# Graph network: spline attention, GINE MLP and two propagation layers, normalised

A Trainium2 kernel in raw Bass, and a series of changes to it. Each change is traced through the code, then its result is given.

Nodes lie on 128 partitions in 782 columns, worked in chunks of 48 columns. Edges come in groups of four 128-edge tiles, fetched and added back by indirect DMAs from GpSimd. An initial pass builds the root term and the state tables. Layer 0 runs the groups with spline weights from `hat`, and layers 1 to 3 alternate `edges` and `nodes`, scatter-adding into zeroed tables `agg`. Many edge and node buffers are overlapping cuts of one SBUF tensor `arena`, so phases must be kept apart. Counting semaphores order the engines: increments of 1 on compute engines, 16 per DMA.

## The inputs

The reference program's inputs, by name, type and shape:

~~~text
x: float32 [100000, 32]
src: int32 [50000]
dst: int32 [50000]
edge_attr_2: float32 [50000, 2]
edge_attr_32: float32 [50000, 32]
node_vec1: float32 [100000, 1]
node_vec1_n2: float32 [100000, 1]
L0_gnn_weight: float32 [25, 32, 32]
L0_gnn_root_weight: float32 [32, 32]
L0_gnn_att_weight: float32 [64]
L0_gnn_bias: float32 [32]
L1_gnn_eps: float32 [5]
L1_gnn_W1: float32 [5, 32, 32]
L1_gnn_b1: float32 [5, 32]
L1_gnn_W2: float32 [5, 32, 32]
L1_gnn_b2: float32 [5, 32]
~~~

## The kernel

This version passes the check below. Parts that the changes do not touch are left out, as marked.

~~~python
from contextlib import ExitStack
import concourse.bass as bass
from concourse import mybir
F32 = mybir.dt.float32
BF16 = mybir.dt.bfloat16
I32 = mybir.dt.int32
ALU = mybir.AluOpType
ACT = mybir.ActivationFunctionType
AX_X = mybir.AxisListType.X
P = 128
G = 4
ROW = G * P
NEG_BIG = -2.0 ** 126
SLOPE = 0.2
LN_EPS = 1e-5
DEN_EPS = 1e-16
PARTS = 3
def ds(start, size):
    return bass.ds(start, size)
def wait(eng, sem, value):
    if not (isinstance(value, int) and value <= 0):
        eng.wait_ge(sem, value)
class Chain:
    def __init__(self, eng, sem, per, first=0):
        self.eng, self.sem, self.per, self.first = eng, sem, per, first
        self.base, self.n = first, 0
    def body(self, number):
        self.base, self.n = self.first + number * self.per, 0
    def step(self, ins):
        ins.then_inc(self.sem, 1)
        self.n += 1
    def wait(self, n=None):
        self.eng.wait_ge(self.sem, self.base + (self.n if n is None else n))
def gnn_program(nc, x, src, dst, edge_attr_2, edge_attr_32, node_vec1, node_vec1_n2,
                spline_w, root_w, att_w, bias, gine_eps, gine_w1, gine_b1, gine_w2, gine_b2, out):
    N, D = x.shape
    E = src.shape[0]
    K = 5
    LAST = gine_eps.shape[0] - 1
    assert P % D == 0 and spline_w.shape[0] == K * K
    B = P // D
    COLS = -(-N // P)
    NT = COLS * P
    LASTP = N - (P - 1) * COLS
    HEAD = 112
    STEP = 3 * B
    CH = 4 * STEP
    CHUNKS = COLS // CH
    TAIL = COLS - CHUNKS * CH
    assert CHUNKS % 2 == 0 and 0 < TAIL < CH
    HALF = CHUNKS // 2
    STEPS = [list(range(0, CH, STEP)), list(range(0, TAIL, STEP))]
    NSTEP = CHUNKS * len(STEPS[0]) + len(STEPS[1])
    SLOT_USES = (HALF + 1, HALF)
    MAIN = E // P
    REST = E - MAIN * P
    TILES = -(-(MAIN + 1) // (2 * G)) * 2 * G
    NG = TILES // G
    assert TILES > MAIN + 1 - (REST == 0) and MAIN % G == 2
    TRASH = NT
    RT = NT + ROW
    SW = D + 3
    AW = D + 1
    def dram(name, rows, width):
        return nc.dram_tensor(name, (rows, width), F32).ap()
# ... lines 66 to 68 left out
    with ExitStack() as ctx:
        def sb(name, shape, dt=F32):
            return ctx.enter_context(nc.sbuf_tensor(name, shape, dt))
        def sem(name):
            return ctx.enter_context(nc.semaphore(name))
        def pair(name):
            return [sem(name + "_0"), sem(name + "_1")]
# ... lines 76 to 105 left out
        deg = hat[0][:, :, :].rearrange("p t k -> p (t k)")[:, COLS:2 * COLS]
        ci = hat[1][:, :, :].rearrange("p t k -> p (t k)")[:, 0:COLS]
        xg = [sb(f"xg{k}", [P, G, D]) for k in range(2)]
        src_at = [sb(f"src_at{k}", [P, G], I32) for k in range(2)]
        dst_at = [sb(f"dst_at{k}", [P, G], I32) for k in range(2)]
        first_at = [sb(f"first_at{k}", [P, G], I32) for k in range(2)]
        key_at = [sb(f"key_at{k}", [P, G]) for k in range(2)]
        st = [sb(f"st{k}", [P, G, SW]) for k in range(2)]
        st_new = [sb(f"st_new{k}", [P, G, SW]) for k in range(2)]
        msg = [sb(f"msg{k}", [P, G, D]) for k in range(2)]
        val = [sb(f"val{k}", [P, G, AW]) for k in range(2)]
        tmax = [sb(f"tmax{k}", [P, 2, G]) for k in range(2)]
        expo = [sb(f"expo{k}", [P, 2, G]) for k in range(2)]
        count = [sb(f"count{k}", [P, G]) for k in range(2)]
        attr = [sb(f"attr{k}", [P, G, D]) for k in range(2)]
        sums = [sb(f"sums{k}", [P, G, AW]) for k in range(2)]
        ARENA = 15168
        ZERO0 = 1048
        arena = sb("arena", [P, ARENA])
        at = [0]
        def cut(shape, start=None):
            if start is not None:
                at[0] = start
            n = 1
            for s in shape:
                n *= s
            v = arena[:, at[0]:at[0] + n]
            at[0] += n
            assert at[0] <= ARENA
            if len(shape) == 2:
                v = v.rearrange("p (a b) -> p a b", a=shape[0])
            if len(shape) == 3:
                v = v.rearrange("p (a b c) -> p a b c", a=shape[0], b=shape[1])
            return v
        same = [cut([G, ROW], 0), cut([G, ROW])]
        same16 = [cut([G * ROW // 2], k * G * ROW).bitcast(BF16).rearrange("p (a b) -> p a b", a=G) for k in range(2)]
        apart = cut([G * ROW // 2], 2 * G * ROW).bitcast(BF16).rearrange("p (a b) -> p a b", a=G)
        key_sb = cut([ROW])
        own = cut([G * P // 2]).bitcast(BF16).rearrange("p (a b) -> p a b", a=G)
        rest = cut([G, AW])
        parts = cut([G * PARTS * AW // 2]).bitcast(BF16).rearrange("p (a c w) -> p a c w", a=G, c=PARTS)
        products = cut([sum(range(1, G + 1)) * P])
        logits16 = products[:, 0:G * ROW // 2].bitcast(BF16).rearrange("p (a b) -> p a b", a=G)
        z = cut([G, K, D])
        ty = cut([G, K, D])
        zt_a = cut([ROW])
        zt_b = cut([ROW])
        lw = cut([G, D])
        assert at[0] <= ARENA - ZERO0
        ZERO = ZERO0
        zeros = cut([ZERO], ARENA - ZERO)
        node_in = [[cut([CH, SW], 0), cut([CH, SW])], [cut([CH, SW]), cut([CH, SW])]]
        y = [cut([CH, D]), cut([CH, D])]
        sq = [cut([CH, D]), cut([CH, D])]
        xT, hT, oT = ([cut([STEP * D]) for _ in range(2)] for _ in range(3))
        scratch = sb("scratch", [P, B, D])
        small = sb("small", [P, 2, 8, CH])
        psum = ctx.enter_context(nc.psum_tensor("psum", [P, 8, 512], F32))
        pool_consts = sem("pool_consts")
        cleared = sem("cleared")
        factors_cleared = sem("factors_cleared")
        pool_turns, sp_turns = sem("pool_turns"), sem("sp_turns")
        edges_in, consts_in, nodes_in, last_stored = sem("edges_in"), sem("consts_in"), sem("nodes_in"), sem("last_stored")
        setup, setup_steps = sem("setup"), sem("setup_steps")
        zeroed = sem("zeroed")
        x_in = pair("x_in")
        turned, turned_sb, mixed, unmixed = sem("turned"), sem("turned_sb"), sem("mixed"), sem("unmixed")
        rooted = sem("rooted")
        init_stored = pair("init_stored")
        e0 = sem("e0_steps")
        rows_at, keys_at, dst_rows_at = sem("rows_at"), sem("keys_at"), sem("dst_rows_at")
        x_got, st_got = pair("x_got"), pair("st_got")
        z_ready, z_turned, z_turned_sb, y_ready = sem("z_ready"), sem("z_turned"), sem("z_turned_sb"), sem("y_ready")
        y_used, t_ready, t_row, max_ready = sem("y_used"), sem("t_ready"), sem("t_row"), sem("max_ready")
        key_row, apart_ready, same_ready = sem("key_row"), sem("apart_ready"), sem("same_ready")
        expo_in, expo_out, val_ready, sum_ready, st_ready = (sem("expo_in"), sem("expo_out"), sem("val_ready"),
                                                             sem("sum_ready"), sem("st_ready"))
        key_copied, own_ready, count_ready = sem("key_copied"), sem("own_ready"), sem("count_ready")
        first_ready = sem("first_ready")
        st_sent = pair("st_sent")
        ge = [None] + [sem(f"e{l}_steps") for l in (1, 2, 3)]
        g_rows_at, g_keys_at, g_firsts_at = sem("g_rows_at"), sem("g_keys_at"), sem("g_firsts_at")
        g_got, attr_in = pair("g_got"), pair("attr_in")
# ... lines 189 to 203 left out
        def table(t, width):
            return t[0:NT, :].rearrange("(p c) w -> p (c w)", p=P)
# ... lines 206 to 212 left out
        def bank(b, width=512):
            return psum[:, b, 0:width]
# ... lines 215 to 218 left out
        def cols(i, s):
            return (2 * i + s) * CH
        def chunks(eng, body):
            body(0, 0, CH)
            body(0, 1, CH)
            with eng.Fori(1, HALF - 1) as i:
                body(i, 0, CH)
                body(i, 1, CH)
            body(HALF - 1, 0, CH)
            body(HALF - 1, 1, CH)
            body(HALF, 0, TAIL)
# ... lines 230 to 249 left out
        def steps_left(lag):
            for m in range(len(STEPS[1]) - lag, len(STEPS[1])):
                number = CHUNKS * len(STEPS[0]) + m
                yield (number, m % 2, STEPS[1][m], TAIL) if m >= 0 else (number, m % 2, STEPS[0][m], CH)
        def groups(eng, body):
            body(0, 0)
            body(0, 1)
            with eng.Fori(1, NG // 2 - 2) as i:
                body(i, 0)
                body(i, 1)
            for i in (NG // 2 - 2, NG // 2 - 1):
                body(i, 0)
                body(i, 1)
        def is_last(i, k, ahead):
            return isinstance(i, int) and 2 * i + k + ahead >= NG
        def after_zeroing(eng):
            eng.wait_ge(zeroed, 16 * 3)
        def after_initial(eng):
            for s in range(2):
                eng.wait_ge(init_stored[s], 32 * SLOT_USES[s] + 32 * (1 - s))
        def after_states(eng):
            for k in range(2):
                eng.wait_ge(st_sent[k], 16 * G * (NG // 2))
        def after_nodes(eng, l):
            for s in range(2):
                eng.wait_ge(x_stored[s], 16 * SLOT_USES[s] * (l + 1))
        def after_edges(eng, l):
            for k in range(2):
                eng.wait_ge(agg_sent[k], 16 * G * (NG // 2) * l)
        def loaded(l, i, s):
            if l == 0:
                return 32 * (i + 1)
            return 32 * SLOT_USES[s] + 16 * ((l - 1) * SLOT_USES[s] + i + 1)
        def last_cols(i, s):
            return max(0, min(CH, LASTP - (2 * i + s) * CH)) if isinstance(i, int) else CH
# ... lines 285 to 289 left out
        def in_layer(l, i, s):
            return l * (CHUNKS + 1) + 2 * i + s
        def attr_loaded(i, k):
            return 16 * (i + 1) + 16 * is_last(i, k, 1)
        E0_STEPS = 12
        N_STEPS = (10, 2, 3, 3)
        block = ctx.enter_context(nc.Block())
        @block.sync
        def _(sp):
# ... lines 299 to 303 left out
            sp.dma_start(attr2[:, 0:MAIN, :].rearrange("p t a -> p (t a)"),
                         edge_attr_2[0:MAIN * P, :].rearrange("(p t) a -> p (t a)", p=P)).then_inc(edges_in, 16)
            sp.dma_start(attr2[0:REST, MAIN, :], edge_attr_2[MAIN * P:E, :]).then_inc(edges_in, 16)
            def const(to, of):
                sp.dma_start(to, of).then_inc(consts_in, 16)
            for j in range(B):
                const(root[j * D:(j + 1) * D, j * D:(j + 1) * D], root_w)
# ... lines 311 to 366 left out
            def load_nodes(l):
                def body(i, s, n):
                    if l == 1:
                        wait(sp, m_h, 2 * i + s - 1)
                    else:
                        wait(sp, n_centred, in_layer(l, i, s) - 1)
                    if l == 0:
                        c = cols(i, s) * SW
                        for t in range(2):
                            sp.dma_start(node_in[s][t][:, 0:n, :].rearrange("p c w -> p (c w)"),
                                         table(state[t], SW)[:, ds(c, n * SW)]).then_inc(n_in[s], 16)
                    else:
                        w = AW if l == 1 else D
                        sp.dma_start(node_in[s][0].rearrange("p c w -> p (c w)")[:, 0:n * w],
                                     table(agg[l], w)[:, ds(cols(i, s) * w, n * w)]).then_inc(n_in[s], 16)
                return body
            def store_nodes(l, i, s, n):
                c = cols(i, s) * D
                if l == 2:
                    sp.wait_ge(n_weighted, 2 * i + s + 1)
                    sp.dma_start(table(xt[3], D)[:, ds(c, n * D)],
                                 node_in[s][1].rearrange("p c w -> p (c w)")[:, 0:n * D]).then_inc(x_stored[s], 16)
                    return
                sp.wait_ge(n_done, in_layer(l, i, s) + 1)
                if l < 3:
                    sp.dma_start(table(xt[l + 1], D)[:, ds(c, n * D)], xs_flat[:, ds(c, n * D)]).then_inc(x_stored[s], 16)
                else:
                    sp.dma_start(out_head[:, ds(c, n * D)], xs_flat[0:HEAD, ds(c, n * D)]).then_inc(out_stored[s], 16)
                    sp.dma_start(out_mid[:, ds(c, n * D)], xs_flat[HEAD:P - 1, ds(c, n * D)]).then_inc(out_stored[s], 16)
            def nodes(l):
                load = load_nodes(l)
                for i in range(2):
                    for s in range(2):
                        load(i, s, CH)
                with sp.Fori(2, HALF) as i:
                    for s in range(2):
                        load(i, s, CH)
                        store_nodes(l, i - 2, s, CH)
                load(HALF, 0, TAIL)
                for i in (HALF - 2, HALF - 1):
                    for s in range(2):
                        store_nodes(l, i, s, CH)
                store_nodes(l, HALF, 0, TAIL)
            after_initial(sp)
            for t in agg[1:]:
                per = RT // P * t.shape[1]
                piece = max(n for n in range(1, ZERO + 1) if per % n == 0)
                sp.dma_start(t.rearrange("(p c) w -> p (c w)", p=P).rearrange("p (a b) -> p a b", b=piece),
                             zeros[:, 0:piece].unsqueeze(1).to_broadcast([P, per // piece, piece])).then_inc(zeroed, 16)
            after_states(sp)
            nodes(0)
            sp.wait_ge(factors_cleared, 1)
            for v, to in ((node_vec1, cj), (node_vec1_n2, ci)):
                for a, b in ((0, HEAD), (HEAD, P - 1)):
                    sp.dma_start(to[a:b, :], v[a * COLS:b * COLS, :].rearrange("(p c) a -> p (c a)", p=b - a)).then_inc(nodes_in, 16)
                sp.dma_start(to[P - 1:P, 0:LASTP], v[(P - 1) * COLS:N, :].rearrange("(p c) a -> p (c a)", p=1)).then_inc(nodes_in, 16)
            groups(sp, load_attr)
            for l in (1, 2, 3):
                after_edges(sp, l)
                nodes(l)
            sp.dma_start(out_last, xs_flat[P - 1:P, 0:LASTP * D]).then_inc(last_stored, 16)
            for s in range(2):
                sp.wait_ge(out_stored[s], 32 * SLOT_USES[s])
            sp.wait_ge(last_stored, 16)
        @block.gpsimd
        def _(pool):
            nc.gpsimd.memset(ident[:, :], 0.0)
            nc.gpsimd.memset(earlier[:, :], 1.0).then_inc(pool_consts, 1)
            nc.gpsimd.iota(spare_i[:, :], [[P, G]], base=TRASH, channel_multiplier=1)
            pool.wait_ge(pool_consts, 1)
            nc.gpsimd.affine_select(out=ident[:, :], in_=ident[:, :], compare_op=ALU.not_equal, fill=1.0,
                                    base=0, pattern=[[-1, P]], channel_multiplier=1)
            nc.gpsimd.affine_select(out=earlier[:, ROW - P:ROW], in_=earlier[:, ROW - P:ROW], compare_op=ALU.is_gt,
                                    fill=0.0, base=0, pattern=[[-1, P]], channel_multiplier=1)
            nc.gpsimd.affine_select(out=key_sb[:, 0:P], in_=earlier[:, 0:P], compare_op=ALU.is_gt,
                                    fill=0.0, base=0, pattern=[[1, P]], channel_multiplier=-1).then_inc(pool_consts, 1)
            def gather(to, of, rows, done):
                pool.sem_inc(pool_turns, 1)
                for t in range(G):
                    nc.gpsimd.indirect_dma_start(to[:, t, :], None, of, bass.IndirectOffsetOnAxis(rows[:, t:t + 1], 0),
                                                 bounds_check=of.shape[0] - 1, oob_is_err=True).then_inc(done, 16)
            def scatter(to, rows, of, done, **add):
                pool.sem_inc(pool_turns, 1)
                for t in range(G):
                    nc.gpsimd.indirect_dma_start(to, bass.IndirectOffsetOnAxis(rows[:, t:t + 1], 0), of[:, t, :], None,
                                                 bounds_check=RT - 1, oob_is_err=True, **add).then_inc(done, 16)
            def gather_x(k):
                gather(xg[k], xt[0], dst_at[k], x_got[k])
            def send_states(i, k):
                pool.wait_ge(st_ready, 2 * i + k + 1)
                pool.wait_ge(first_ready, 2 * i + k + 1)
                scatter(state[k], first_at[k], st_new[k], st_sent[k])
            def body0(i, k):
                pool.wait_ge(rows_at, 2 * i + k + 1)
                wait(pool, st_sent[k], 16 * G * i)
                gather(st[k], state[k], src_at[k], st_got[k])
                if not (isinstance(i, int) and 2 * i + k == 0):
                    send_states(i - 1 + k, 1 - k)
                for ahead in (2, 3) if isinstance(i, int) and 2 * i + k == 0 else (3,):
                    if not is_last(i, k, ahead):
                        pool.wait_ge(dst_rows_at, 2 * i + k + ahead + 1)
                        pool.wait_ge(z_ready, 2 * i + k + ahead - 1)
                        gather_x((k + ahead) % 2)
            for k in range(2):
                pool.wait_ge(dst_rows_at, k + 1)
                gather_x(k)
            after_initial(pool)
            groups(pool, body0)
            send_states(NG // 2 - 1, 1)
            def nodes(l):
                def flat(t, n):
                    return t.rearrange("p c w -> p (c w)")[:, 0:n * D].rearrange("p (c w) -> p c w", w=D)
                def factor(f, n):
                    return f.unsqueeze(2).to_broadcast([P, n, D])
                def scale(i, s, n):
                    if l == 0:
                        pool.wait_ge(n_share, 2 * i + s + 1)
                        v, f = node_in[s][1][:, 0:n, 2:2 + D], small[:, s, 3, 0:n]
                    else:
                        pool.wait_ge(n_in[s], loaded(l, i, s))
                        v, f = flat(node_in[s][0], n), (deg if l == 2 else ci)[:, ds(cols(i, s), n)]
                    ins = nc.gpsimd.tensor_tensor(v, v, factor(f, n), ALU.mult)
                    if l == 0:
                        ins.then_inc(n_shared, 1)
                        pool.wait_ge(n_shared, 2 * i + s + 1)
                        pool.sem_inc(pool_turns, 1)
                        ins = nc.gpsimd.tensor_tensor(v, v, xs[:, ds(cols(i, s), n), :], ALU.add)
                    ins.then_inc(n_scaled, 1)
                def finish(i, s, n):
                    x_now = xs[:, ds(cols(i, s), n), :]
                    if l != 2:
                        pool.wait_ge(n_rstd, in_layer(l, i, s) + 1)
                        pool.sem_inc(pool_turns, 1)
                        nc.gpsimd.tensor_tensor(x_now, y[s][:, 0:n, :], factor(small[:, s, 7, 0:n], n),
                                                ALU.mult).then_inc(n_done, 1)
                    else:
                        pool.wait_ge(n_done, in_layer(l, i, s) + 1)
                        wait(pool, x_stored[s], 16 * (2 * SLOT_USES[s] + i))
                        nc.gpsimd.tensor_tensor(flat(node_in[s][1], n), x_now, factor(cj[:, ds(cols(i, s), n)], n),
                                                ALU.mult).then_inc(n_weighted, 1)
                def body(i, s, n):
                    if l == 0:
                        scale(i, s, n)
                    if l >= 2 and behind(i, s):
                        scale(*behind(i, s))
                    if before(i, s):
                        finish(*before(i, s))
                if l == 2:
                    pool.wait_ge(n_share, CHUNKS + 2)
                if l >= 2:
                    scale(0, 0, CH)
                chunks(pool, body)
                finish(HALF, 0, TAIL)
            nodes(0)
            def edges(l):
                def get(i, k):
                    pool.wait_ge(g_rows_at, (l - 1) * NG + 2 * i + k + 1)
                    gather(xg[k], xt[l], src_at[k], g_got[k])
                def body(i, k):
                    g = (l - 1) * NG + 2 * i + k
                    pool.wait_ge(g_sum_sb, g + 1)
                    pool.wait_ge(g_firsts_at, g + 1)
                    wait(pool, agg_sent[1 - k], 16 * G * ((l - 1) * (NG // 2) + i + k))
                    scatter(agg[l], first_at[k], sums[k][:, :, 0:AW if l == 1 else D], agg_sent[k], compute_op=ALU.add)
                    if not is_last(i, k, 2):
                        get(i + 1, k)
# ... lines 533 to 545 left out
        def _(act):
# ... lines 547 to 554 left out
            def stage_dst(i, k):
                copy(dst_at[k][:, :], dst_row[:, ds((2 * i + k) * G, G)]).then_inc(dst_rows_at, 1)
            def stage_keys(i, k, key, done):
                copy(key_at[k][:, :], key[:, ds((2 * i + k) * G, G)]).then_inc(done, 1)
            def stage_src(i, k, done):
                copy(src_at[k][:, :], src_row[:, ds((2 * i + k) * G, G)]).then_inc(done, 1)
# ... lines 561 to 571 left out
            def key_row0(i, k):
                g = 2 * i + k
                act.wait_ge(key_row, g + 1)
                wait(act, apart_ready, g)
                copy(key_sb, bank(0)).then_inc(key_copied, 1)
            def same0(i, k):
                g = 2 * i + k
# ... lines 579 to 584 left out
            def body0(i, k):
                g = 2 * i + k
                if not is_last(i, k, 3):
                    act.wait_ge(z_ready, g + 2)
                    stage_dst(i + 1 + k, 1 - k)
                if not is_last(i, k, 2):
# ... lines 591 to 604 left out
            key_row0(0, 0)
            act.wait_ge(z_ready, 1)
            stage_dst(1, 0)
            turned0(0, 1)
# ... lines 609 to 611 left out
            def nodes(l):
                def square(i, s, n):
                    q = in_layer(l, i, s)
                    act.wait_ge(n_centred, q + 1)
                    wait(act, n_var, q - 1)
                    nc.scalar.activation(sq[s][:, 0:n, :], y[s][:, 0:n, :], ACT.Square, scale=D ** -0.5).then_inc(n_squared, 1)
                def deviation(i, s, n):
                    act.wait_ge(n_var, in_layer(l, i, s) + 1)
                    nc.scalar.activation(small[:, s, 7, 0:n], small[:, s, 6, 0:n], ACT.Sqrt,
                                         bias=ln_eps[:, 0:1]).then_inc(n_std, 1)
                def turn(step, k, c, n):
                    rows, wide = sizes(n, c)
                    act.wait_ge(m_turned, step + 1)
                    wait(act, m_hid, step - 1)
                    copy(xT[k][0:rows, 0:wide], psum[0:rows, k, 0:wide]).then_inc(m_turned_sb, 1)
                def hidden(step, k, c, n):
                    rows, wide = sizes(n, c)
                    act.wait_ge(m_hid, step + 1)
                    wait(act, m_out, step - 1)
                    nc.scalar.activation(hT[k][0:rows, 0:wide], psum[0:rows, 2 + k, 0:wide], ACT.Relu,
                                         bias=b1[0:rows, 0:1]).then_inc(m_hid_sb, 1)
                def result(step, k, c, n):
                    rows, wide = sizes(n, c)
                    act.wait_ge(m_out, step + 1)
                    wait(act, m_back, step - 1)
                    nc.scalar.activation(oT[k][0:rows, 0:wide], psum[0:rows, 4 + k, 0:wide], ACT.Relu,
                                         bias=b2[0:rows, 0:1]).then_inc(m_out_sb, 1)
                def body(i, s, n):
                    if before(i, s):
                        deviation(*before(i, s))
                    if l == 0:
                        act.wait_ge(n_expo_in, 2 * i + s + 1)
                        v = small[:, s, 0:2, 0:n]
                        nc.scalar.activation(v, v, ACT.Exp).then_inc(n_expo_out, 1)
                    square(i, s, n)
                def body_mlp(i, s, n):
                    two = before(i, s) and before(*before(i, s)[:2])
                    for m, (a, b, c) in enumerate(zip(*(steps_at(i, s, n, lag) for lag in range(3)))):
                        turn(*a)
                        if b:
                            hidden(*b)
                        if c:
                            result(*c)
                        if m == 0 and two:
                            square(*two)
                    if two:
                        deviation(*two)
                if l == 1:
                    chunks(act, body_mlp)
                    for st_ in steps_left(1):
                        hidden(*st_)
                    for st_ in steps_left(2):
                        result(*st_)
                    for q in ((HALF - 1, 1, CH), (HALF, 0, TAIL)):
                        square(*q)
                        deviation(*q)
                else:
                    chunks(act, body)
                    deviation(HALF, 0, TAIL)
            after_states(act)
            nodes(0)
            def edges(l):
# ... lines 674 to 676 left out
                def body(i, k):
                    g = (l - 1) * NG + 2 * i + k
                    act.wait_ge(g_got[k], 16 * G * ((l - 1) * (NG // 2) + i + 1))
                    if not is_last(i, k, 2):
                        act.wait_ge(g_key_row, g + 1)
                        act.wait_ge(g_same, g + 1)
                        prepare(i + 1, k)
                    if l == 1:
                        act.wait_ge(g_sent_in, g + 1)
                        wait(act, g_sum, g - 1)
                        nc.scalar.activation(val[k][:, :, 0:D], xg[k][:, :, :], ACT.Relu).then_inc(g_relu, 1)
                    wait(act, agg_sent[k], 16 * G * ((l - 1) * (NG // 2) + i))
                    if l > 1:
                        copy(first_at[k][:, :], dst_first[:, ds((2 * i + k) * G, G)]).then_inc(g_firsts_at, 1)
                    act.wait_ge(g_sum, g + 1)
                    w = AW if l == 1 else D
                    copy(sums[k][:, :, 0:w], bank(6 + k, G * w).rearrange("p (t w) -> p t w", w=w)).then_inc(g_sum_sb, 1)
# ... lines 694 to 702 left out
        def _(pe):
# ... lines 704 to 740 left out
            def turn0(i, k):
                g = 2 * i + k
                pe.wait_ge(z_ready, g + 1)
                wait(pe, z_turned_sb, g)
                for t in range(G):
# ... lines 746 to 810 left out
            def edges(l):
# ... lines 812 to 816 left out
                def body(i, k):
                    g = (l - 1) * NG + 2 * i + k
                    if not is_last(i, k, 1):
                        prepare(i + k, 1 - k)
                    pe.wait_ge(g_same, g + 1)
                    if l == 1:
                        pe.wait_ge(g_relu, g + 1)
                    else:
                        pe.wait_ge(g_got[k], 16 * G * ((l - 1) * (NG // 2) + i + 1))
                    wait(pe, g_sum_sb, g - 1)
                    of = val[k] if l == 1 else xg[k]
                    sum_shared(k, same[k], lambda b: of[:, b, :], AW if l == 1 else D, g_sum)
# ... lines 829 to 877 left out
        def _(dve):
            v = nc.vector
            begin = Chain(dve, setup_steps, 0)
            def link(ins):
                begin.step(ins)
                begin.wait()
            v.memset(src_row[:, MAIN:TILES], -1)
            v.memset(dst_row[:, MAIN:TILES], -1)
            for t in (root, w1, w2):
                v.memset(t[:, :], 0.0)
            v.memset(attr2[:, MAIN:TILES, :], 0.0).then_inc(cleared, 1)
            dve.wait_ge(edges_in, 16 * 6)
            dve.wait_ge(pool_consts, 2)
            for row, key in ((src_row, src_key), (dst_row, dst_key)):
                v.tensor_copy(key[:, :], row[:, :])
            link(v.tensor_copy(spare[:, :], spare_i[:, :]))
            for row, key in ((src_row, src_key), (dst_row, dst_key)):
                v.tensor_scalar(row[:, :], key[:, :], 0.0, None, ALU.max)
            v.memset(one[:, :], 1.0)
            v.memset(ln_eps[:, :], LN_EPS)
            v.memset(one16[:, :], 1.0)
            v.tensor_copy(earlier_own[:, :], key_sb[:, 0:P])
            link(v.memset(zeros, 0.0))
            for key, rel in ((src_key, src_rel), (dst_key, dst_rel)):
                link(v.tensor_tensor(rel[:, :].rearrange("p (n t) -> p n t", t=G),
                                     key[:, :].rearrange("p (n t) -> p n t", t=G),
                                     spare[:, :].unsqueeze(1).to_broadcast([P, NG, G]), ALU.subtract))
                link(v.scalar_tensor_tensor(out=rel[:, :], in0=key[:, :], scalar=0.0, in1=rel[:, :],
                                            op0=ALU.is_ge, op1=ALU.mult))
            dve.sem_inc(setup, 1)
            dve.wait_ge(consts_in, 16 * (5 * B + K + 4))
            link(v.tensor_tensor(scratch[:, :, :], root[:, 0:P].rearrange("p (a b) -> p a b", a=B),
                                 att1[:, :].unsqueeze(1).to_broadcast([P, B, D]), ALU.mult))
            link(v.tensor_reduce(root[:, P:P + B], scratch[:, :, :], AX_X, ALU.add))
            link(v.tensor_tensor(root[:, 0:P], root[:, 0:P], ident[:, :], ALU.add))
            link(v.tensor_scalar(eps1[:, :], eps1[:, :], 1.0, None, ALU.add))
            for s in range(2):
                link(v.memset(node_in[s][0], 0.0))
                link(v.memset(node_in[s][0][:, :, 1], NEG_BIG))
            dve.sem_inc(setup, 1)
            def root_body(i, s, n):
                wait(dve, init_stored[s], 32 * i)
                for step, k, c, n in steps_at(i, s, n, 0):
                    w = min(STEP, n - c)
                    nb, per = -(-w // B), min(B, w)
                    dve.wait_ge(mixed, step + 1)
                    o = psum[:, 2 + k, 0:nb * (P + B)].rearrange("p (b f) -> p b f", f=P + B)
                    v.tensor_tensor(
                        xs[:, ds(cols(i, s) + c, w), :].rearrange("p (b a) d -> p b a d", b=nb),
                        o[:, :, 0:per * D].rearrange("p b (a d) -> p b a d", d=D),
                        bias_b[:, :].unsqueeze(1).unsqueeze(1).to_broadcast([P, nb, per, D]), ALU.add)
                    v.tensor_copy(node_in[s][0][:, c:c + w, 0].rearrange("p (b a) -> p b a", b=nb),
                                  o[:, :, P:P + per]).then_inc(unmixed, 1)
                dve.wait_ge(unmixed, step + 1)
                dve.sem_inc(rooted, 1)
            chunks(dve, root_body)
            p4 = attr2[:, :, :]
            link(v.tensor_scalar(p4, p4, float(K - 1), 0.0, ALU.mult, ALU.max))
            link(v.tensor_scalar(p4, p4, float(K - 1), None, ALU.min))
            up = zt_a[:, 0:TILES]
            for d in range(2):
                for n in range(K):
                    link(v.tensor_scalar(up, attr2[:, :, d], -1.0, float(n + 1), ALU.mult, ALU.add))
                    link(v.tensor_scalar(hat[d][:, :, n], attr2[:, :, d], float(1 - n), None, ALU.add))
                    link(v.tensor_tensor(hat[d][:, :, n], hat[d][:, :, n], up, ALU.min))
                link(v.tensor_scalar(hat[d][:, :, :], hat[d][:, :, :], 0.0, None, ALU.max))
            c = Chain(dve, e0, 0)
            def first_edges(k, counts, rel, to, done):
                c.step(v.scalar_tensor_tensor(out=count[k][:, :], in0=counts, scalar=0.0, in1=rel,
                                              op0=ALU.is_equal, op1=ALU.mult))
                c.wait()
                for t in to[1:]:
                    v.tensor_tensor(t, count[k][:, :], spare[:, :], ALU.add)
                v.tensor_tensor(to[0], count[k][:, :], spare[:, :], ALU.add).then_inc(done, 1)
            def count_earlier(k):
                for a in range(G):
                    w = (a + 1) * P
                    at = a * (a + 1) // 2 * P
                    last = v.tensor_tensor_reduce(out=products[:, at:at + w], in0=same[k][:, a, 0:w],
                                                  in1=earlier[:, ROW - w:ROW], scale=1.0, scalar=0.0,
                                                  op0=ALU.mult, op1=ALU.add, accum_out=count[k][:, a:a + 1])
                c.step(last)
            def knots0(i, k):
                g = 2 * i + k
                dve.wait_ge(x_got[k], 16 * G * (i + 1))
                wait(dve, z_turned, g)
                h = hat[0][:, ds(g * G, G), :]
                v.tensor_tensor(z, xg[k][:, :, :].unsqueeze(2).to_broadcast([P, G, K, D]),
                                h.unsqueeze(3).to_broadcast([P, G, K, D]), ALU.mult).then_inc(z_ready, 1)
            def apart0(i, k):
                g = 2 * i + k
# ... lines 969 to 981 left out
            def message0(i, k):
# ... lines 983 to 995 left out
                c.wait()
                v.tensor_reduce(tmax[k][:, 0, :], lw, AX_X, ALU.add).then_inc(t_ready, 1)
            def first0(i, k):
                dve.wait_ge(count_ready, 2 * i + k + 1)
                wait(dve, st_sent[k], 16 * G * i)
                first_edges(k, psum[:, 6 + k, 500:500 + G], src_rel[:, ds((2 * i + k) * G, G)],
                            [first_at[k][:, :]], first_ready)
# ... lines 1003 to 1008 left out
            def body0(i, k):
# ... lines 1010 to 1048 left out
                c.step(v.tensor_tensor(st_new[k][:, :, 2:SW], st[k][:, :, 2:SW],
                                       expo[k][:, 1, :].unsqueeze(2).to_broadcast([P, G, AW]), ALU.mult))
                if ahead:
                    max0(j, o)
                    own0(j, o)
                dve.wait_ge(sum_ready, g + 1)
                c.step(v.tensor_reduce(rest, bank(6 + k, G * PARTS * AW).rearrange(
                    "p (t c w) -> p t w c", t=G, c=PARTS), AX_X, ALU.add))
                c.wait()
                v.tensor_tensor(st_new[k][:, :, 2:SW], st_new[k][:, :, 2:SW], rest, ALU.add).then_inc(st_ready, 1)
                if ahead:
                    first0(j, o)
                    assert c.n == E0_STEPS or is_last(i, k, 2), c.n
            after_initial(dve)
            c.per = 0
            knots0(0, 0)
            knots0(0, 1)
            message0(0, 0)
            apart0(0, 0)
            own0(0, 0)
            dve.wait_ge(t_row, 1)
            first0(0, 0)
            max0(0, 0)
            c.first, c.per = c.n, E0_STEPS
            groups(dve, body0)
            def nodes(l):
                c = Chain(dve, n_steps[l], N_STEPS[l])
                def front(i, s, n, halfway):
                    q = in_layer(l, i, s)
                    sm = lambda j: small[:, s, j, 0:n]
                    wide = lambda a: a.unsqueeze(2).to_broadcast([P, n, D])
                    x_now = xs[:, ds(cols(i, s), n), :]
                    yy = y[s][:, 0:n, :]
                    if l == 0:
# ... lines 1083 to 1097 left out
                        c.wait()
                        v.tensor_tensor(sm(3), sm(1), sm(2), ALU.mult).then_inc(n_share, 1)
                        c.step(v.tensor_tensor(sm(4), sm(0), sm(2), ALU.mult))
                        c.wait()
# ... lines 1102 to 1108 left out
                    elif l == 1:
                        wait(dve, n_done, q - 1)
                        for step, k, c0, n_ in steps_at(i, s, n, 0):
                            w = min(STEP, n_ - c0)
                            dve.wait_ge(m_back, step + 1)
                            v.tensor_tensor(y[s][:, c0:c0 + w, :],
                                            psum[:, 6 + k, 0:w * D].rearrange("p (c d) -> p c d", d=D),
                                            xs[:, ds(cols(i, s) + c0, w), :], ALU.add).then_inc(m_back_used, 1)
                        halfway()
                        dve.wait_ge(m_back_used, step + 1)
# ... lines 1119 to 1130 left out
                def variance(i, s, n):
                    dve.wait_ge(n_squared, in_layer(l, i, s) + 1)
                    v.tensor_reduce(small[:, s, 6, 0:n], sq[s][:, 0:n, :], AX_X, ALU.add).then_inc(n_var, 1)
                def back(i, s, n):
                    q = in_layer(l, i, s)
                    dve.wait_ge(n_std, q + 1)
                    v.reciprocal(small[:, s, 7, 0:n], small[:, s, 7, 0:n]).then_inc(n_rstd, 1)
                    if l == 2:
                        dve.wait_ge(n_rstd, q + 1)
                        v.tensor_tensor(xs[:, ds(cols(i, s), n), :], y[s][:, 0:n, :],
                                        small[:, s, 7, 0:n].unsqueeze(2).to_broadcast([P, n, D]),
                                        ALU.mult).then_inc(n_done, 1)
                def mlp_input(i, s, n):
                    dve.wait_ge(n_in[s], loaded(l, i, s))
# ... lines 1145 to 1147 left out
                    v.scalar_tensor_tensor(
                        out=node_in[s][1].rearrange("p c w -> p (c w)")[:, 0:n * D].rearrange("p (c w) -> p c w", w=D),
                        in0=xs[:, ds(cols(i, s), n), :], scalar=eps1[:, 0:1], in1=a[:, :, 0:D],
                        op0=ALU.mult, op1=ALU.add).then_inc(m_h, 1)
                def body(i, s, n):
                    c.body(2 * i + s)
                    if l == 1 and not (isinstance(i, int) and 2 * i + s + 2 > CHUNKS):
                        mlp_input(i + 1, s, TAIL if isinstance(i, int) and i == HALF - 1 else CH)
                    last = before(i, s)
                    if last:
                        variance(*last)
                    front(i, s, n, lambda: last and back(*last))
                    assert c.n == N_STEPS[l]
# ... lines 1161 to 1173 left out
            def edges(l):
                nonlocal c
                c = Chain(dve, ge[l], 2)
                def body(i, k):
                    c.body(2 * i + k)
                    g = (l - 1) * NG + 2 * i + k
                    dve.wait_ge(g_key_row, g + 1)
                    wait(dve, g_sum, g - 1)
                    for a in range(G):
                        w = (a + 1) * P
                        last = v.tensor_scalar(same[k][:, a, 0:w], bank(k)[:, 0:w], key_at[k][:, a:a + 1], None,
                                               ALU.is_equal)
                    last.then_inc(g_same, 1)
                    if l == 1:
                        dve.wait_ge(attr_in[k], attr_loaded(i, k))
                        dve.wait_ge(g_got[k], 16 * G * (i + 1))
                        v.tensor_tensor(xg[k][:, :, :], xg[k][:, :, :], attr[k][:, :, :], ALU.add).then_inc(g_sent_in, 1)
                        dve.wait_ge(g_same, g + 1)
                        count_earlier(k)
                        c.wait()
                        wait(dve, agg_sent[k], 16 * G * i)
                        cs = ds((2 * i + k) * G, G)
                        first_edges(k, count[k][:, :], dst_rel[:, cs], [first_at[k][:, :], dst_first[:, cs]], g_firsts_at)
# ... lines 1197 to 1206 left out
_INS = ['x', 'src', 'dst', 'edge_attr_2', 'edge_attr_32', 'node_vec1', 'node_vec1_n2', 'L0_gnn_weight',
        'L0_gnn_root_weight', 'L0_gnn_att_weight', 'L0_gnn_bias', 'L1_gnn_eps', 'L1_gnn_W1', 'L1_gnn_b1',
        'L1_gnn_W2', 'L1_gnn_b2']
_OUTS = [((100000, 32), 'float32')]
def kernel(**inputs):
# ... lines 1212 to 1217 left out
    for name in _INS:
        a = _np.ascontiguousarray(inputs[name])
        arrays[f"in_{name}_dram"] = a
        args.append(nc.dram_tensor(f"in_{name}_dram", a.shape, _mybir.dt.from_np(a.dtype), kind="ExternalInput").ap())
    for i, (shape, dtype) in enumerate(_OUTS):
        dt = _mybir.dt.from_np(_np.dtype(dtype))
        args.append(nc.dram_tensor(f"out_{i}_dram", shape, dt, kind="ExternalOutput").ap())
# ... lines 1225 to 1229 left out
~~~

## The check

Each version is built for the chip and then run in the instruction-level simulator with its race detector on. The run must end, and the outputs must be finite and agree with the reference within bounds. A version can fail by a data race (a PSUM bank conflict among them), a semaphore race, a deadlock, NaN or inf, wrong values, a read of memory that it has not written, or a refusal by the build. The simulator fills memory that was never written with NaN and refuses most reads of bytes that still belong to an earlier tile.

## Change 1, to the kernel above

~~~diff
--- before.py
+++ after.py
@@ -120,7 +120,6 @@
         attr = [sb(f"attr{k}", [P, G, D]) for k in range(2)]
         sums = [sb(f"sums{k}", [P, G, AW]) for k in range(2)]
         ARENA = 15168
-        ZERO0 = 1048
         arena = sb("arena", [P, ARENA])
         at = [0]
         def cut(shape, start=None):
@@ -151,9 +150,8 @@
         zt_a = cut([ROW])
         zt_b = cut([ROW])
         lw = cut([G, D])
-        assert at[0] <= ARENA - ZERO0
-        ZERO = ZERO0
-        zeros = cut([ZERO], ARENA - ZERO)
+        ZERO_COLS = -(-(RT // P) // (NG - 8))
+        zeros = cut([ZERO_COLS * AW])
         node_in = [[cut([CH, SW], 0), cut([CH, SW])], [cut([CH, SW]), cut([CH, SW])]]
         y = [cut([CH, D]), cut([CH, D])]
         sq = [cut([CH, D]), cut([CH, D])]
@@ -171,6 +169,7 @@
         x_in = pair("x_in")
         turned, turned_sb, mixed, unmixed = sem("turned"), sem("turned_sb"), sem("mixed"), sem("unmixed")
         rooted = sem("rooted")
+        hat_steps, hats_ready = sem("hat_steps"), sem("hats_ready")
         init_stored = pair("init_stored")
         e0 = sem("e0_steps")
         rows_at, keys_at, dst_rows_at = sem("rows_at"), sem("keys_at"), sem("dst_rows_at")
@@ -262,8 +261,10 @@
                 body(i, 1)
         def is_last(i, k, ahead):
             return isinstance(i, int) and 2 * i + k + ahead >= NG
+        ZERO_GROUPS = RT // P // ZERO_COLS
+        ZERO_REST = RT // P - ZERO_GROUPS * ZERO_COLS
         def after_zeroing(eng):
-            eng.wait_ge(zeroed, 16 * 3)
+            eng.wait_ge(zeroed, 16 * 3 * (ZERO_GROUPS + (ZERO_REST > 0)))
         def after_initial(eng):
             for s in range(2):
                 eng.wait_ge(init_stored[s], 32 * SLOT_USES[s] + 32 * (1 - s))
@@ -407,12 +408,18 @@
                     for s in range(2):
                         store_nodes(l, i, s, CH)
                 store_nodes(l, HALF, 0, TAIL)
+            def clear(first, n):
+                for t in agg[1:]:
+                    w = t.shape[1]
+                    sp.dma_start(t.rearrange("(p c) w -> p (c w)", p=P)[:, ds(first * w, n * w)],
+                                 zeros[:, 0:n * w]).then_inc(zeroed, 16)
             after_initial(sp)
-            for t in agg[1:]:
-                per = RT // P * t.shape[1]
-                piece = max(n for n in range(1, ZERO + 1) if per % n == 0)
-                sp.dma_start(t.rearrange("(p c) w -> p (c w)", p=P).rearrange("p (a b) -> p a b", b=piece),
-                             zeros[:, 0:piece].unsqueeze(1).to_broadcast([P, per // piece, piece])).then_inc(zeroed, 16)
+            with sp.Fori(0, ZERO_GROUPS) as i:
+                sp.wait_ge(z_ready, i + 1)
+                sp.sem_inc(sp_turns, 1)
+                clear(i * ZERO_COLS, ZERO_COLS)
+            if ZERO_REST:
+                clear(ZERO_GROUPS * ZERO_COLS, ZERO_REST)
             after_states(sp)
             nodes(0)
             sp.wait_ge(factors_cleared, 1)
@@ -450,6 +457,31 @@
                 for t in range(G):
                     nc.gpsimd.indirect_dma_start(to, bass.IndirectOffsetOnAxis(rows[:, t:t + 1], 0), of[:, t, :], None,
                                                  bounds_check=RT - 1, oob_is_err=True, **add).then_inc(done, 16)
+            def knot_weights():
+                hats = Chain(pool, hat_steps, 0)
+                above, below = (t.rearrange("p c w -> p (c w)")[:, 0:TILES * (K - 2)].rearrange(
+                    "p (t n) -> p t n", n=K - 2) for t in sq)
+                def scaled(out, of, a, b, *ops):
+                    hats.step(nc.gpsimd.tensor_scalar(out, of, a, b, *ops))
+                scaled(attr2[:, :, :], attr2[:, :, :], float(K - 1), 0.0, ALU.mult, ALU.max)
+                hats.wait()
+                scaled(attr2[:, :, :], attr2[:, :, :], float(K - 1), None, ALU.min)
+                for d in range(2):
+                    hats.wait()
+                    for n in range(K - 1):
+                        scaled(above[:, :, n] if n < K - 2 else hat[d][:, :, K - 1], attr2[:, :, d],
+                               -float(n), 0.0, ALU.add, ALU.max)
+                    hats.wait()
+                    scaled(above, above, 1.0, None, ALU.min)
+                    scaled(hat[d][:, :, K - 1], hat[d][:, :, K - 1], 1.0, None, ALU.min)
+                    hats.wait()
+                    scaled(hat[d][:, :, 0], above[:, :, 0], -1.0, 1.0, ALU.mult, ALU.add)
+                    scaled(below[:, :, 0:K - 3], above[:, :, 1:K - 2], -1.0, 1.0, ALU.mult, ALU.add)
+                    scaled(below[:, :, K - 3], hat[d][:, :, K - 1], -1.0, 1.0, ALU.mult, ALU.add)
+                    hats.wait()
+                    hats.step(nc.gpsimd.tensor_tensor(hat[d][:, :, 1:K - 1], above, below, ALU.mult))
+                hats.wait()
+                pool.sem_inc(hats_ready, 1)
             def gather_x(k):
                 gather(xg[k], xt[0], dst_at[k], x_got[k])
             def send_states(i, k):
@@ -470,6 +502,7 @@
             for k in range(2):
                 pool.wait_ge(dst_rows_at, k + 1)
                 gather_x(k)
+            knot_weights()
             after_initial(pool)
             groups(pool, body0)
             send_states(NG // 2 - 1, 1)
@@ -931,16 +964,6 @@
                 dve.wait_ge(unmixed, step + 1)
                 dve.sem_inc(rooted, 1)
             chunks(dve, root_body)
-            p4 = attr2[:, :, :]
-            link(v.tensor_scalar(p4, p4, float(K - 1), 0.0, ALU.mult, ALU.max))
-            link(v.tensor_scalar(p4, p4, float(K - 1), None, ALU.min))
-            up = zt_a[:, 0:TILES]
-            for d in range(2):
-                for n in range(K):
-                    link(v.tensor_scalar(up, attr2[:, :, d], -1.0, float(n + 1), ALU.mult, ALU.add))
-                    link(v.tensor_scalar(hat[d][:, :, n], attr2[:, :, d], float(1 - n), None, ALU.add))
-                    link(v.tensor_tensor(hat[d][:, :, n], hat[d][:, :, n], up, ALU.min))
-                link(v.tensor_scalar(hat[d][:, :, :], hat[d][:, :, :], 0.0, None, ALU.max))
             c = Chain(dve, e0, 0)
             def first_edges(k, counts, rel, to, done):
                 c.step(v.scalar_tensor_tensor(out=count[k][:, :], in0=counts, scalar=0.0, in1=rel,
@@ -1059,6 +1082,7 @@
                 if ahead:
                     first0(j, o)
                     assert c.n == E0_STEPS or is_last(i, k, 2), c.n
+            dve.wait_ge(hats_ready, 1)
             after_initial(dve)
             c.per = 0
             knots0(0, 0)
~~~

The change moves the knot-weight computation from the Vector engine to `knot_weights` on GpSimd with `sq` as scratch, re-cuts `zeros` after `lw`, and clears `agg` in pieces paced by `z_ready`. Two things are to be checked: whether `hat` is complete before `knots0` reads it, and whether `zeros`, filled during setup, still holds 0.0 when each `clear` reads it.

`knot_weights` raises `hat_steps` 2 times for the scaling of `attr2` and 10 times for each `d`, 22 in all, each on the instruction itself. The last `hats.wait()` asks for 22 before `pool.sem_inc(hats_ready, 1)`, and `dve.wait_ge(hats_ready, 1)` stands ahead of `knots0(0, 0)`. So `hat` is complete when it is read.

With N = 100000 and D = 32, `lw` ends at column 9930 of `arena` and `sq[0]` starts at 9792, so `zeros` begins 138 columns into `sq[0]`. `deg` needs 1564 of the `K * TILES` columns of `hat[0]`, so `TILES` is at least 320 and `NG` at least 80. `ZERO_COLS` is then at most 11 and `zeros` at most 363 columns, while `above` covers at least 960. `zeros` lies wholly inside `above`.

The setup memset carries the first increment after the clamp of `dst_row`, so Pool's wait on `dst_rows_at` follows it. `knot_weights` then overwrites `zeros` with clipped edge coordinates, from tile 46 on. Every `clear` stands behind a wait for a later `z_ready`, so it stores those values in `agg`, and the scatters add onto them.

Verdict: it gives wrong values.

Result: the version gave wrong values.

~~~text
output 0 (100000, 32): relative error 5.494e-01 (under 2e-2 is asked for); farthest at (15455, 18): -0.2788626253604889 for 2.2945680618286133
~~~

## Change 2, to the kernel above

~~~diff
--- before.py
+++ after.py
@@ -896,8 +896,7 @@
             v.memset(one[:, :], 1.0)
             v.memset(ln_eps[:, :], LN_EPS)
             v.memset(one16[:, :], 1.0)
-            v.tensor_copy(earlier_own[:, :], key_sb[:, 0:P])
-            link(v.memset(zeros, 0.0))
+            link(v.tensor_copy(earlier_own[:, :], key_sb[:, 0:P]))
             for key, rel in ((src_key, src_rel), (dst_key, dst_rel)):
                 link(v.tensor_tensor(rel[:, :].rearrange("p (n t) -> p n t", t=G),
                                      key[:, :].rearrange("p (n t) -> p n t", t=G),
~~~

The change deletes the Vector memset of `zeros` during setup and moves its `link` onto the copy into `earlier_own`. Two things are to be checked: whether `zeros` holds 0.0 from some other write when the sync engine's DMAs spread it over `agg`, and whether the `setup_steps` chain still orders the copy and the memsets before it ahead of their readers.

`zeros` is cut at `ARENA - ZERO`, columns 14120 to 15167 of `arena`. The later cuts put `hT[1]` at 14016, `oT[0]` at 14400 and `oT[1]` at 14784, so it shares columns with these three. Their printed writers are `hidden` and `result`, which run in `nodes(1)`, after the layer-1 scatters into `agg`. The deleted `v.memset(zeros, 0.0)` was the write that filled these columns beforehand.

The sync engine passes `after_initial(sp)` and issues the zeroing DMAs. For `agg[1]`, `per` is 786 * 33 = 25938, and its largest divisor up to 1048 is 786, so the DMA reads columns 14120 to 14905. No fill has reached them, and the read of `arena` is refused. A chip would be harmed too, since it would spread stale bytes over `agg`.

The chain holds. The `link` on the copy is step 2 of `setup_steps`, as the memset's was. The memsets of `one`, `ln_eps` and `one16` stand ahead of the copy in the same FIFO queue. The fault is the missing fill alone.

Verdict: it reads memory that it has not written, or goes out of bounds.

Result: the version read memory that it had not written, or went out of bounds.

~~~text
RuntimeError: Attempt to read data for sbuf tensor arena (id: 64) accessed memory that's uninitialized
~~~

## Change 3, to the kernel above

~~~diff
--- before.py
+++ after.py
@@ -120,7 +120,6 @@
         attr = [sb(f"attr{k}", [P, G, D]) for k in range(2)]
         sums = [sb(f"sums{k}", [P, G, AW]) for k in range(2)]
         ARENA = 15168
-        ZERO0 = 1048
         arena = sb("arena", [P, ARENA])
         at = [0]
         def cut(shape, start=None):
@@ -151,9 +150,8 @@
         zt_a = cut([ROW])
         zt_b = cut([ROW])
         lw = cut([G, D])
-        assert at[0] <= ARENA - ZERO0
-        ZERO = ZERO0
-        zeros = cut([ZERO], ARENA - ZERO)
+        ZERO_COLS = -(-(RT // P) // (NG - 8))
+        zeros = cut([ZERO_COLS * AW])
         node_in = [[cut([CH, SW], 0), cut([CH, SW])], [cut([CH, SW]), cut([CH, SW])]]
         y = [cut([CH, D]), cut([CH, D])]
         sq = [cut([CH, D]), cut([CH, D])]
@@ -171,6 +169,7 @@
         x_in = pair("x_in")
         turned, turned_sb, mixed, unmixed = sem("turned"), sem("turned_sb"), sem("mixed"), sem("unmixed")
         rooted = sem("rooted")
+        hat_steps, hats_ready = sem("hat_steps"), sem("hats_ready")
         init_stored = pair("init_stored")
         e0 = sem("e0_steps")
         rows_at, keys_at, dst_rows_at = sem("rows_at"), sem("keys_at"), sem("dst_rows_at")
@@ -262,8 +261,10 @@
                 body(i, 1)
         def is_last(i, k, ahead):
             return isinstance(i, int) and 2 * i + k + ahead >= NG
+        ZERO_GROUPS = RT // P // ZERO_COLS
+        ZERO_REST = RT // P - ZERO_GROUPS * ZERO_COLS
         def after_zeroing(eng):
-            eng.wait_ge(zeroed, 16 * 3)
+            eng.wait_ge(zeroed, 16 * 3 * (ZERO_GROUPS + (ZERO_REST > 0)))
         def after_initial(eng):
             for s in range(2):
                 eng.wait_ge(init_stored[s], 32 * SLOT_USES[s] + 32 * (1 - s))
@@ -407,12 +408,18 @@
                     for s in range(2):
                         store_nodes(l, i, s, CH)
                 store_nodes(l, HALF, 0, TAIL)
+            def clear(first, n):
+                for t in agg[1:]:
+                    w = t.shape[1]
+                    sp.dma_start(t.rearrange("(p c) w -> p (c w)", p=P)[:, ds(first * w, n * w)],
+                                 zeros[:, 0:n * w]).then_inc(zeroed, 16)
             after_initial(sp)
-            for t in agg[1:]:
-                per = RT // P * t.shape[1]
-                piece = max(n for n in range(1, ZERO + 1) if per % n == 0)
-                sp.dma_start(t.rearrange("(p c) w -> p (c w)", p=P).rearrange("p (a b) -> p a b", b=piece),
-                             zeros[:, 0:piece].unsqueeze(1).to_broadcast([P, per // piece, piece])).then_inc(zeroed, 16)
+            with sp.Fori(0, ZERO_GROUPS) as i:
+                sp.wait_ge(z_ready, i + 1)
+                sp.sem_inc(sp_turns, 1)
+                clear(i * ZERO_COLS, ZERO_COLS)
+            if ZERO_REST:
+                clear(ZERO_GROUPS * ZERO_COLS, ZERO_REST)
             after_states(sp)
             nodes(0)
             sp.wait_ge(factors_cleared, 1)
@@ -450,6 +457,31 @@
                 for t in range(G):
                     nc.gpsimd.indirect_dma_start(to, bass.IndirectOffsetOnAxis(rows[:, t:t + 1], 0), of[:, t, :], None,
                                                  bounds_check=RT - 1, oob_is_err=True, **add).then_inc(done, 16)
+            def knot_weights():
+                hats = Chain(pool, hat_steps, 0)
+                above, below = (t.rearrange("p c w -> p (c w)")[:, 0:TILES * (K - 2)].rearrange(
+                    "p (t n) -> p t n", n=K - 2) for t in sq)
+                def scaled(out, of, a, b, *ops):
+                    hats.step(nc.gpsimd.tensor_scalar(out, of, a, b, *ops))
+                scaled(attr2[:, :, :], attr2[:, :, :], float(K - 1), 0.0, ALU.mult, ALU.max)
+                hats.wait()
+                scaled(attr2[:, :, :], attr2[:, :, :], float(K - 1), None, ALU.min)
+                for d in range(2):
+                    hats.wait()
+                    for n in range(K - 1):
+                        scaled(above[:, :, n] if n < K - 2 else hat[d][:, :, K - 1], attr2[:, :, d],
+                               -float(n), 0.0, ALU.add, ALU.max)
+                    hats.wait()
+                    scaled(above, above, 1.0, None, ALU.min)
+                    scaled(hat[d][:, :, K - 1], hat[d][:, :, K - 1], 1.0, None, ALU.min)
+                    hats.wait()
+                    scaled(hat[d][:, :, 0], above[:, :, 0], -1.0, 1.0, ALU.mult, ALU.add)
+                    scaled(below[:, :, 0:K - 3], above[:, :, 1:K - 2], -1.0, 1.0, ALU.mult, ALU.add)
+                    scaled(below[:, :, K - 3], hat[d][:, :, K - 1], -1.0, 1.0, ALU.mult, ALU.add)
+                    hats.wait()
+                    hats.step(nc.gpsimd.tensor_tensor(hat[d][:, :, 1:K - 1], above, below, ALU.mult))
+                hats.wait()
+                pool.sem_inc(hats_ready, 1)
             def gather_x(k):
                 gather(xg[k], xt[0], dst_at[k], x_got[k])
             def send_states(i, k):
@@ -470,6 +502,7 @@
             for k in range(2):
                 pool.wait_ge(dst_rows_at, k + 1)
                 gather_x(k)
+            knot_weights()
             after_initial(pool)
             groups(pool, body0)
             send_states(NG // 2 - 1, 1)
@@ -931,16 +964,6 @@
                 dve.wait_ge(unmixed, step + 1)
                 dve.sem_inc(rooted, 1)
             chunks(dve, root_body)
-            p4 = attr2[:, :, :]
-            link(v.tensor_scalar(p4, p4, float(K - 1), 0.0, ALU.mult, ALU.max))
-            link(v.tensor_scalar(p4, p4, float(K - 1), None, ALU.min))
-            up = zt_a[:, 0:TILES]
-            for d in range(2):
-                for n in range(K):
-                    link(v.tensor_scalar(up, attr2[:, :, d], -1.0, float(n + 1), ALU.mult, ALU.add))
-                    link(v.tensor_scalar(hat[d][:, :, n], attr2[:, :, d], float(1 - n), None, ALU.add))
-                    link(v.tensor_tensor(hat[d][:, :, n], hat[d][:, :, n], up, ALU.min))
-                link(v.tensor_scalar(hat[d][:, :, :], hat[d][:, :, :], 0.0, None, ALU.max))
             c = Chain(dve, e0, 0)
             def first_edges(k, counts, rel, to, done):
                 c.step(v.scalar_tensor_tensor(out=count[k][:, :], in0=counts, scalar=0.0, in1=rel,
@@ -1059,7 +1082,9 @@
                 if ahead:
                     first0(j, o)
                     assert c.n == E0_STEPS or is_last(i, k, 2), c.n
+            dve.wait_ge(hats_ready, 1)
             after_initial(dve)
+            v.memset(zeros, 0.0)
             c.per = 0
             knots0(0, 0)
             knots0(0, 1)
~~~

The change moves the knot weights to GpSimd in `knot_weights`, clears `agg` in pieces paced by `z_ready`, re-cuts `zeros` after `lw`, and adds a memset of `zeros` after the `hats_ready` and `after_initial` waits. Two things are to be checked: whether that memset lands between the last scratch use of `sq` and the first `clear`, and whether every `clear` finishes reading `zeros` before `nodes(0)` overwrites it.

`zeros` starts at column 9930, inside `sq[0]`, which spans 9792 to 11327. The final `hats.wait()` collects all 22 increments of `hat_steps` before `hats_ready` rises, and the memset follows `dve.wait_ge(hats_ready, 1)`, so Pool has finished with `sq`. The memset precedes `knots0(0, 0)` on Vector's queue, strict FIFO by the Trainium skill ("PSUM — Partial Sum Buffer"). That `knots0` raises `z_ready` to 1, and the first `clear` waits for 1.

`ZERO_COLS * (NG - 8)` is at least 786, so `ZERO_GROUPS` is at most `NG - 8`, and `NG` increments of `z_ready` let the loop end. All clears are then issued on SP's queue ahead of the loads of `nodes(0)`. Both kinds of DMA span 128 partitions and use all 16 rings.

The Trainium skill ("DMA: Bandwidth & Descriptors") states that within one queue of one engine a later descriptor's completion means the earlier one has finished reading. So the loaded first chunk implies that `zeros` has been read. `square` writes `sq[0]` only after `n_centred` for that chunk, whose work starts from the loaded tables.

Verdict: it passes the check.

Result: the version passed the check.

## Change 4, on top of change 3

~~~diff
--- before.py
+++ after.py
@@ -120,6 +120,7 @@
         attr = [sb(f"attr{k}", [P, G, D]) for k in range(2)]
         sums = [sb(f"sums{k}", [P, G, AW]) for k in range(2)]
         ARENA = 15168
+        ZERO0 = 1048
         arena = sb("arena", [P, ARENA])
         at = [0]
         def cut(shape, start=None):
@@ -929,8 +930,7 @@
             v.memset(one[:, :], 1.0)
             v.memset(ln_eps[:, :], LN_EPS)
             v.memset(one16[:, :], 1.0)
-            v.tensor_copy(earlier_own[:, :], key_sb[:, 0:P])
-            link(v.memset(zeros, 0.0))
+            link(v.tensor_copy(earlier_own[:, :], key_sb[:, 0:P]))
             for key, rel in ((src_key, src_rel), (dst_key, dst_rel)):
                 link(v.tensor_tensor(rel[:, :].rearrange("p (n t) -> p n t", t=G),
                                      key[:, :].rearrange("p (n t) -> p n t", t=G),
~~~

The change deletes the setup memset of `zeros`, puts its `link` on the copy into `earlier_own`, and restores the constant `ZERO0`. Two things are to be checked: whether the memset of `zeros` after `after_initial(dve)` precedes every read by `clear`, and whether the `setup_steps` chain still covers the copy and the unlinked memsets before it.

`v.memset(zeros, 0.0)` behind `after_initial(dve)` writes all `ZERO_COLS * AW` columns. It stands ahead of `knots0(0, 0)` on Vector's queue, which the Trainium skill ("TensorE: Matmul & The Clock Gate") gives as strict FIFO, and that `knots0` makes the first increment of `z_ready`. SP's loop waits for `i + 1`, at least 1, and the remaining piece comes after the loop. A `clear` reads `zeros[:, 0:n * w]` with `n` at most `ZERO_COLS` and `w` 33 or 32, all inside the filled columns. The wait on `hats_ready` keeps Pool's scratch values in `sq[0]`, which overlaps `zeros`, ahead of the memset. The setup memset's content was overwritten by that scratch in any case.

In setup, the copy into `spare` is step 1 of `setup_steps`. The `link` on the copy into `earlier_own` is step 2, the number the deleted memset had, and four links for `rel` bring the count to 6 before `dve.sem_inc(setup, 1)`. The memsets of `one`, `ln_eps` and `one16` precede the copy in the same FIFO queue, so step 2 covers them. `ZERO0` only names a number.

Verdict: it passes the check.

Result: the version passed the check.
